# A change to a kernel

A Trainium2 kernel in raw Bass. Each change is traced through the code before it is run; then its result is given, and at the end why.

## The inputs

From the reference program:

~~~python
kernel_name = 'mk_sandwich_d1_jaxref_r4_d6cbc8'
~~~

The reference program's inputs, by name, type and shape:

~~~text
L0_attn_x: float32 [4, 1024, 256]
L0_attn_W_in: float32 [512, 256]
L0_attn_conv_w: float32 [256, 3]
L0_attn_W_x: float32 [96, 256]
L0_attn_W_dt: float32 [256, 64]
L0_attn_b_dt: float32 [256]
L0_attn_A_log: float32 [256, 16]
L0_attn_D_param: float32 [256]
L0_attn_W_C: float32 [256, 16]
L0_attn_W_out: float32 [256, 256]
L0_ffn_gate_w: float32 [8, 256]
L0_ffn_W1: float32 [8, 256, 1024]
L0_ffn_b1: float32 [8, 1024]
L0_ffn_W2: float32 [8, 1024, 256]
L0_ffn_b2: float32 [8, 256]
L0_ffn_sW1: float32 [256, 1024]
L0_ffn_sb1: float32 [1024]
L0_ffn_sW2: float32 [1024, 256]
L0_ffn_sb2: float32 [256]
~~~

## The kernel

This version passes the check below. Parts that the changes do not touch are left out, as marked.

~~~python
import concourse.bass as bass
from concourse import mybir
from contextlib import ExitStack
T, D, F, E, NB, TB = 4096, 256, 1024, 8, 4, 1024
NTOK = T // 128
ROWS = 256
NTILE = (2 * T + E * (ROWS - 1)) // ROWS
NCOL = NTILE * ROWS // 128
CI, CT, CO, CM8, CTH, CTI, CMH, CEP, CP, CR, CV = 0, 128, 256, 384, 392, 408, 448, 456, 457, 458, 586
CW = 650
class Queues:
    ENGINES = ("tensor", "vector", "scalar", "gpsimd", "sync")
    def __init__(self, sem):
        self.items = {e: [] for e in self.ENGINES}
        self.sems = {e: sem("s_" + e) for e in self.ENGINES}
        self.count = {e: 0 for e in self.ENGINES}
    def op(self, engine, fn, *after):
# ... lines 18 to 23 stand in the diff
        return (lane.sem, lane.count, lane.sem)
    def play(self, engine, eng):
        seen = {}
        for fn, after, sem, n in self.items[engine]:
            for s, value, key in after:
# ... lines 29 to 35 stand in the diff
class Ring:
    def __init__(self, bufs):
        self.bufs, self.free, self.at = bufs, [() for _ in bufs], -1
        self.held = set()
    def take(self):
        assert len(self.held) < len(self.bufs)
        self.at = (self.at + 1) % len(self.bufs)
        while self.at in self.held:
            self.at = (self.at + 1) % len(self.bufs)
        self.held.add(self.at)
        return self.at, self.bufs[self.at], self.free[self.at]
    def give(self, i, *after):
        self.held.discard(i)
        self.free[i] = after
def build(nc, x, W_inT, conv_w, W_xT, W_dtT, b_dt, A_log, D_param, W_CT, W_outT, gate_wT,
          W1, b1, W2, b2, sW1, sb1, sW2, sb2, cst, sel, out):
    f32, bf16, i32, u32 = mybir.dt.float32, mybir.dt.bfloat16, mybir.dt.int32, mybir.dt.uint32
    ALU, ACT, AX = mybir.AluOpType, mybir.ActivationFunctionType, mybir.AxisListType
    x1_d = nc.dram_tensor("x1_d", [T, D], f32, kind="Internal").ap()
    xn_d = nc.dram_tensor("xn_d", [T, D], f32, kind="Internal").ap()
    sh_d = nc.dram_tensor("sh_d", [T, D], f32, kind="Internal").ap()
    z_d = nc.dram_tensor("z_d", [2 * T, D], f32, kind="Internal").ap()
    ctx = ExitStack()
    with ctx:
        def sb(name, shape, dt=f32):
            return ctx.enter_context(nc.sbuf_tensor(name, shape, dt))
        def sem(name):
            return ctx.enter_context(nc.semaphore(name))
        lanes = {}
        def lane(name):
            if name not in lanes:
                lanes[name] = Lane(sem("l_" + name))
            return lanes[name]
        q = Queues(sem)
        op, dma = q.op, q.dma
        C = sb("C", [128, CW])
        SEL = sb("SEL", [96, 16], bf16)
        ident, tri, ones = C[:, CI:CI + 128], C[:, CT:CT + 128], C[:, CO:CO + 128]
# ... lines 74 to 76 left out
        wxz = sb("wxz", [128, 2, 512])
        wx = sb("wx", [128, 2, 176])
        wdc = sb("wdc", [80, 256])
        wout = sb("wout", [128, 2, 256])
        wg = sb("wg", [128, 2, 8])
        cw = sb("cw", [128, 2, 3])
        bdt = sb("bdt", [128, 2])
        nea = sb("nea", [128, 2, 16])
        Dp = sb("Dp", [128, 2])
        s1 = sb("s1", [128, 2, F])
        s2 = sb("s2", [128, 8, D])
        sb1t = sb("sb1t", [128, 8])
        sb2t = sb("sb2t", [128, D])
# ... lines 90 to 94 left out
        stats = sb("stats", [128, 8, 6])
        mv = sb("mv", [128, 8, 2])
        rs = sb("rs", [128, 8])
        nm = sb("nm", [128, 8])
        ARENA = 45060
        arena = sb("arena", [128, ARENA])
        at = [0]
        def cut(n):
# ... lines 103 to 109 stand in the diff
            return a.rearrange("(j p) d -> p j d", p=128)
        nT = cut(2048).rearrange("p (c t) -> p c t", c=2)
# ... lines 112 to 118 stand in the diff
        xcp = TA.rearrange("p (c t) -> p c t", c=2)
# ... lines 120 to 141 stand in the diff
            for h in range(4):
                x_t[b, h] = dma("sync", lane(f"x{h}"), lambda e, h=h: e.dma_start(
                    xnb[:, 2 * h:2 * h + 2, :], rows8(x[b])[:, 2 * h:2 * h + 2, :]), *st["TA"])
        load_x(0)
        load(C[:, :], cst)
        load(cw[:, :, :], conv_w.rearrange("(c p) k -> p c k", p=128))
        t_c = load(wxz[:, :, :], W_inT.rearrange("(c p) e -> p c e", p=128))
        z_wx = op("gpsimd", lambda e: e.memset(wx[:, :, :], 0.0))
        wxv = W_xT.rearrange("(c p) e -> p c e", p=128)
        pieces = [(0, 0, 64), (64, 80, 16)] + [(80 + 32 * g, 64, 16) for g in range(3)]
        for to, fr, n in pieces:
            t_wx = dma("sync", lane("wx"), lambda e, to=to, fr=fr, n=n: e.dma_start(
                wx[:, :, to:to + n], wxv[:, :, fr:fr + n]), z_wx)
        load(wdc[0:64, :], W_dtT, "v")
        load(wdc[64:80, :], W_CT, "v")
        load(bdt[:, :], b_dt, "v")
        load(nea[:, :, :], A_log.rearrange("(c p) n -> p c n", p=128), "v")
        load(SEL[:, :], sel, "v")
        load(Dp[:, :], D_param, "v")
        load(wout[:, :, :], W_outT.rearrange("(c p) e -> p c e", p=128), "v")
        t_v = load(wg[:, :, :], gate_wT.rearrange("(c p) e -> p c e", p=128), "v")
        load(s1[:, :, :], sW1.rearrange("(c p) f -> p c f", p=128), "s")
# ... lines 164 to 186 stand in the diff
                for c in range(2):
                    i, ps, fr = gen.take()
                    for j in range(4):
                        t = op("tensor", lambda e, j=j, c=c, h=h, ps=ps: e.transpose(
# ... lines 191 to 235 stand in the diff
                    for k in range(2):
# ... lines 237 to 248 stand in the diff
                i, ps, fr = gen.take()
                for k in range(2):
                    t = op("tensor", lambda e, sl=sl, k=k, ps=ps: e.matmul(
                        ps[0:80, :], wx[:, k, 0:80], xs[p][:, k, sl],
                        start=k == 0, stop=k == 1), *txs, t_wx, *fr)
                t = op("scalar", lambda e, sl=sl, ps=ps: e.copy(
                    dcb[p][0:80, sl], ps[0:80, :]), t, *st.get(f"dc{p}", ()))
                tdc.append(t)
                gen.give(i, t)
                yield
            r["dc"] = tdc[1]
            v, m = [], []
            for h in range(2):
                sl = slice(512 * h, 512 * h + 512)
# ... lines 263 to 282 stand in the diff
                for k in range(2):
                    tm = op("tensor", lambda e, sl=sl, k=k, ps=ps: e.matmul(
                        ps[0:96, :], wx[:, k, 80:176], xs[p][:, k, sl],
                        start=k == 0, stop=k == 1), *fr)
                tm = op("scalar", lambda e, sl=sl, ps=ps: e.copy(btmp[0][:, sl], ps[0:96, :]), tm, *cv)
# ... lines 288 to 308 stand in the diff
            t1 = op("vector", lambda e: e.tensor_copy(bst[p][0:64, :], btmp[1][0:64, :]), t)
            t = op("vector", lambda e: e.tensor_tensor(
                btmp[0][0:32, :], btmp[1][0:32, :], bst[p][0:32, :], ALU.subtract), t1)
            r["bst"] = op("vector", lambda e: e.tensor_copy(bst[p][0:32, :], btmp[0][0:32, :]), t)
            st["TA"] = (r["bst"],)
            if b + 1 < NB:
# ... lines 315 to 403 stand in the diff
                    for k in range(2):
                        t = op("tensor", lambda e, g=g, j=j, k=k, ps=ps: e.matmul(
# ... lines 406 to 438 stand in the diff
                    t = op("tensor", lambda e, j=j, k=k, ps=ps: e.matmul(
                        ps[:, 8 * j:8 * j + 8], nT[:, k, 128 * j:128 * j + 128], wg[:, k, :],
                        start=k == 0, stop=k == 1), *xt[j // 4], *fr)
            t = op("scalar", lambda e, ps=ps: e.copy(
                lg[:, 8 * b:8 * b + 8, :], ps[:, 0:64].rearrange("p (j e) -> p j e", j=8)), t)
# ... lines 444 to 450 stand in the diff
                hw = []
                for f in range(0, 8, 2):
                    i, ps, fr = gen.take()
                    for a in range(2):
                        for k in range(2):
                            t = op("tensor", lambda e, f=f + a, a=a, k=k, g=g, ps=ps: e.matmul(
                                ps[:, 256 * a:256 * a + 256], s1[:, k, 128 * f:128 * f + 128],
                                nT[:, k, 256 * g:256 * g + 256], start=k == 0, stop=k == 1), t_s, *xt, *fr)
# ... lines 459 to 468 stand in the diff
                    for f in range(8):
# ... lines 470 to 476 stand in the diff
                for j in range(2):
                    t2 = op("vector", lambda e, j=j, ps=ps, O=O: e.tensor_tensor(
                        O[:, j, :], sb2t[:, :], ps[:, 256 * j:256 * j + 256], ALU.add), t, t_s, *fo)
                gen.give(i, t2)
                o = dma("sync", lane(f"sh{io}"), lambda e, g=g, O=O: e.dma_start(
# ... lines 482 to 517 stand in the diff
        at[0] = kept
        oh_at = at[0]
        OHp = cut(2 * 4096).rearrange("p (n m) -> p n m", m=128)
        OHq = cut(2 * 32 * NCOL).rearrange("p (n m) -> p n m", m=NCOL)
        rb = cut(256 * 12)
        at3 = [0]
        def r3(n=256):
            at3[0] += n
# ... lines 526 to 528 left out
        def over_e(a):
            return a.unsqueeze(2).to_broadcast([128, NTOK, 8])
        def over_j(a):
            return a.unsqueeze(1).to_broadcast([128, NTOK, 8])
        pr, oh1, oh2, eq, M, pre, tot, inc = (r3() for _ in range(8))
        mx, z, ix, m1, m2, cnt = (r3(32) for _ in range(6))
        nt, ts, te, bs = (r3(8) for _ in range(4))
        ntb = r3(128)
        te8 = cut(NTILE * 8)
        texf = cut(NTILE)
        posi, qi, pi = (cut(64).bitcast(i32) for _ in range(3))
        posf, qf, pf = cut(64), cut(64), cut(64)
# ... lines 541 to 564 left out
        for x8 in range(8):
            t2 = dve(lambda e, x8=x8: e.tensor_tensor_scan(
# ... lines 567 to 580 left out
        t2 = dve(lambda e: e.tensor_tensor(pre, pre, inc, ALU.add), t2)
        t2 = dve(lambda e: e.tensor_tensor(pre, pre, tot, ALU.subtract), t2)
# ... lines 583 to 593 left out
        for h in range(4):
            sl = slice(16 * h, 16 * h + 16)
# ... lines 596 to 603 left out
            for n in range(16 * h, 16 * h + 16):
                t2 = op("tensor", lambda e, n=n: e.matmul(
# ... lines 606 to 608 left out
        for _ in fill:
            pass
        t = dve(lambda e: e.tensor_scalar(vt, TAB, float(2 * T), None, ALU.add), t2)
        t_v2 = dve(lambda e: e.tensor_copy(ids[:, :], vt), t)
        t_idg = dve(lambda e: e.tensor_scalar(idg[:, :], ids[:, :], T - 1, None, ALU.bitwise_and), t_v2)
        t = dve(lambda e: e.tensor_tensor(z, m1, m2, ALU.add))
        t = dve(lambda e: e.reciprocal(z, z), t)
        dve(lambda e: e.tensor_tensor(wts[:, 0, :], m1, z, ALU.mult), t)
        t_w = dve(lambda e: e.tensor_tensor(wts[:, 1, :], m2, z, ALU.mult), t)
        w1v = W1.rearrange("e (c p) f -> e p c f", p=128)
        w2v = W2.rearrange("e (c p) h -> e p c h", p=128)
        NW = 2
        ringW = Ring([(cut(2048).rearrange("p (c f) -> p c f", c=2),
                       cut(2048).rearrange("p (c h) -> p c h", c=8), cut(8), cut(256)) for _ in range(NW)])
        ringG = Ring([cut(512).rearrange("p (j d) -> p j d", j=2) for _ in range(3)])
        ringX = Ring([cut(512).rearrange("p (c t) -> p c t", c=2) for _ in range(2)])
        ringH = Ring([cut(2048).rearrange("p (f t) -> p f t", f=8) for _ in range(2)])
        ringY = Ring([cut(512).rearrange("p (j d) -> p j d", j=2) for _ in range(3)])
        pX, pH, pY = Ring(PS[0:2]), Ring(PS[3:6]), Ring(PS[6:8])
        done = [(q.sems[e], q.count[e], e) for e in ("tensor", "scalar", "vector")]
        regs = {}
        def read(i):
            def fn(e):
# ... lines 632 to 638 stand in the diff
            iw, W, fw = ringW.take()
# ... lines 640 to 648 stand in the diff
                t = dma("gpsimd", lane(f"G{ig}"), lambda e, g=g, j=j: e.indirect_dma_start(
                    g[:, j, :], None, xn_d,
                    bass.IndirectOffsetOnAxis(ap=idg[:, 2 * i + j:2 * i + j + 1].bitcast(u32), axis=0)),
                    t_idg, *fg, *last)
            G[i] = (ig, g, t)
        def turn(i):
            ig, g, t_g = G[i]
            ix_, ps, fr = pX.take()
            for c in range(2):
                for j in range(2):
                    t = op("tensor", lambda e, c=c, j=j, ps=ps, g=g: e.transpose(
                        ps[:, 256 * c + 128 * j:256 * c + 128 * j + 128], g[:, j, 128 * c:128 * c + 128],
                        ident), t_g, *done, *fr)
# ... lines 662 to 668 stand in the diff
            weights(i)
        for i in range(3):
            gather(i)
        turn(0)
        scat = []
        for i in range(NTILE):
            iw, (w1, w2, bb1, bb2), t_wt = Ws[i]
            ixs, xT, t_x = XT[i]
            ih, h, fh = ringH.take()
            hw = []
            for f in range(0, 8, 2):
                ip, ps, fr = pH.take()
                for a in range(2):
                    for k in range(2):
                        t = op("tensor", lambda e, f=f + a, a=a, k=k, ps=ps, w1=w1, xT=xT: e.matmul(
                            ps[:, 256 * a:256 * a + 256], w1[:, k, 128 * f:128 * f + 128], xT[:, k, :],
                            start=k == 0, stop=k == 1), t_x, t_wt, *fr)
                for a in range(2):
                    t2 = op("scalar", lambda e, f=f + a, a=a, ps=ps, h=h, bb1=bb1: e.activation(
                        h[:, f, :], ps[:, 256 * a:256 * a + 256], ACT.Gelu, bias=bb1[:, f:f + 1]), t, t_wt, *fh)
                    hw.append(t2)
                pH.give(ip, t2)
# ... lines 691 to 693 left out
            ip, ps, fr = pY.take()
# ... lines 695 to 701 left out
            for j in range(2):
                t2 = op("vector", lambda e, j=j, ps=ps, y=y, bb2=bb2: e.tensor_tensor(
# ... lines 704 to 726 left out
        def load_l(b):
            il, (XX, S), fl = Lb[b]
            rows = slice(TB * b, TB * (b + 1))
            dma("sync", lane(f"L{il}"), lambda e, rows=rows, S=S: e.dma_start(
                S, rows8(sh_d[rows, :])), *done, *R[b]["sh"], *fl)
            Lb[b] += (dma("sync", lane(f"L{il}"), lambda e, rows=rows, XX=XX: e.dma_start(
                XX, rows8(x1_d[rows, :])), *R[b]["stored"], *fl),)
        for b in range(3):
            load_l(b)
        for b in range(NB):
            if b == 3:
                Lb[b] = ringL.take()
                load_l(b)
            il, (XX, S), fl, t_l = Lb[b]
            sw = []
            for g in range(4):
                iz, Z, fz = ringZ.take()
                for k in range(2):
                    r0 = T * k + TB * b + 256 * g
                    t_z = dma("scalar" if k else "sync", lane(f"Z{iz}"), lambda e, k=k, Z=Z, r0=r0: e.dma_start(
                        Z[k], rows8(z_d[r0:r0 + 256, :])), *scat, *last, *fz)
                for j in range(2 * g, 2 * g + 2):
                    n = 8 * b + j
                    for k in range(2):
                        t = dve(lambda e, j=j, n=n, k=k, S=S, Z=Z: e.scalar_tensor_tensor(
                            S[:, j, :], Z[k][:, j % 2, :], wts[:, k, n:n + 1], S[:, j, :], ALU.mult, ALU.add),
# ... lines 753 to 759 stand in the diff
                t = dve(lambda e, XX=XX, S=S, sl=sl: e.tensor_tensor(
                    XX[:, sl, :], XX[:, sl, :], S[:, sl, :], ALU.add), w[4 * h + 3], t_l)
                outs.append(dma("sync", lane(f"out{h}"), lambda e, b=b, XX=XX, sl=sl: e.dma_start(
                    rows8(out[b])[:, sl, :], XX[:, sl, :]), t))
            ringL.give(il, *outs)
        block = ctx.enter_context(nc.Block())
        @block.tensor
        def _(eng):
            q.play("tensor", eng)
        @block.vector
        def _(eng):
            q.play("vector", eng)
        @block.scalar
        def _(eng):
            q.play("scalar", eng)
        @block.gpsimd
        def _(eng):
            q.play("gpsimd", eng)
        @block.sync
        def _(eng):
            q.play("sync", eng)
            for ln in lanes.values():
                eng.wait_ge(ln.sem, ln.count)
def kernel(**inputs):
# ... lines 784 to 809 left out
    A, Fp = "L0_attn_", "L0_ffn_"
# ... lines 811 to 828 left out
~~~

## The check

Each version is built for the chip and then run in the instruction-level simulator with its race detector on. The run must end, and the outputs must be finite and agree with the reference within bounds. A version can fail by a data race, a semaphore race, a deadlock, NaN or inf, wrong values, a read of memory that it has not written, or a refusal by the build. The simulator fills memory that was never written with NaN and refuses most reads of bytes that still belong to an earlier tile. The race detector takes semaphore waits and drains, with what follows from them, as order. Queue order serves between TensorE's matmuls and transposes, except in the row-tile case below; on another engine it does not order a compute instruction's write after an earlier compute instruction's read, whatever the distance. It also counts as data races, when nothing orders them, two engines on one PSUM bank and 32-partition quadrant, reads included; two matmuls from different row tiles of one tiling mode into one bank and quadrant; and two Pool instructions in which different Q7 cores both read or both write the same 16 partitions, the cores being counted from each operand's start partition. A wait on an engine's compute instruction covers its earlier compute instructions. Most reads of SBUF or PSUM bytes last written under another tensor's name are refused, padding included.

## Change 1, to the kernel above

~~~diff
--- before.py
+++ after.py
@@ -18,6 +18,8 @@
         self.count[engine] += 1
         self.items[engine].append((fn, after, self.sems[engine], 1))
         return (self.sems[engine], self.count[engine], engine)
+    def bare(self, engine, fn, *after):
+        self.items[engine].append((fn, after, None, 0))
     def dma(self, engine, lane, fn, *after):
         lane.count += 16
         self.items[engine].append((fn, after, lane.sem, 16))
@@ -29,7 +31,9 @@
                 if seen.get(key, 0) < value:
                     eng.wait_ge(s, value)
                     seen[key] = value
-            fn(eng).then_inc(sem, n)
+            i = fn(eng)
+            if sem:
+                i.then_inc(sem, n)
 class Lane:
     def __init__(self, sem):
         self.sem, self.count = sem, 0
@@ -103,7 +107,8 @@
             at[0] += n
             assert at[0] <= ARENA, at[0]
             return arena[:, at[0] - n:at[0]]
-        PS = [ctx.enter_context(nc.psum_tensor(f"ps{i}", [128, 512], f32)) for i in range(8)]
+        PSUM = ctx.enter_context(nc.psum_tensor("psum", [128, 8 * 512], f32))
+        PS = [PSUM[:, 512 * i:512 * i + 512] for i in range(8)]
         def load(dst, src, name="w"):
             return dma("sync", lane(name), lambda e: e.dma_start(dst, src))
         def rows8(a):
@@ -112,7 +117,7 @@
         hT = cut(2048).rearrange("p (f t) -> p f t", f=8)
         ringO = Ring([cut(512).rearrange("p (j d) -> p j d", j=2) for _ in range(2)])
         kept = at[0]
-        X = cut(2048).rearrange("p (j d) -> p j d", j=8)
+        ringX1 = Ring([cut(512).rearrange("p (j d) -> p j d", j=2) for _ in range(2)])
         TA = cut(2052)
         TBb = cut(2048)
         xnb = TA[:, 0:2048].rearrange("p (j d) -> p j d", j=8)
@@ -120,22 +125,23 @@
         btmp = [TA[0:96, 0:1024], TA[0:96, 1024:2048]]
         xnT = TBb.rearrange("p (c t) -> p c t", c=2)
         spt = xnT
-        dbl = [[cut(2048).rearrange("p (c t) -> p c t", c=2) for _ in range(2)] for _ in range(3)]
-        xs, dts, us = dbl
+        xs, dts = [[cut(2048).rearrange("p (c t) -> p c t", c=2) for _ in range(2)] for _ in range(2)]
+        us = cut(2048).rearrange("p (c t) -> p c t", c=2)
         zsl = [cut(2048).rearrange("p (j d) -> p j d", j=8) for _ in range(2)]
         dcb = [cut(1024) for _ in range(2)]
         bst = [cut(512).bitcast(bf16) for _ in range(2)]
-        ringA = Ring([cut(1024) for _ in range(2)])
+        ringA = Ring([cut(1024) for _ in range(4)])
         ringB = Ring([cut(1024) for _ in range(2)])
-        ringS = Ring([cut(1024) for _ in range(5)])
+        ringS = Ring([cut(1024) for _ in range(6)])
         PA, PB = cut(2048), cut(2048)
         yb = PA.rearrange("p (c t) -> p c t", c=2)
+        nb = PA.rearrange("p (j d) -> p j d", j=8)
         gb = PB.rearrange("p (j d) -> p j d", j=8)
         Cs = cut(1024)
         gen = Ring(PS[6:8])
-        bbr = Ring([PS[0:2], PS[2:4]])
-        ssum = PS[4:6]
-        st = {"ln": (), "TA": (), "TB": (), "PA": (), "PB": (), "hT": (), "Cs": (), "X": (), "nT": ()}
+        bbr = Ring([PSUM[:, 0:1024], PSUM[:, 1024:2048]])
+        ssum = PSUM[:, 2048:3072]
+        st = {"ln": (), "TA": (), "TB": (), "PA": (), "PB": (), "hT": (), "Cs": (), "nT": (), "u": [(), ()]}
         R = {}
         x_t = {}
         def load_x(b):
@@ -164,23 +170,27 @@
         load(s2[:, :, :], sW2.rearrange("(c p) h -> p c h", p=128), "s")
         load(sb1t[:, :], sb1, "s")
         t_s = load(sb2t[:, :], sb2.unsqueeze(0).to_broadcast([128, D]), "s")
+        def exp_ln():
+            q.bare("scalar", lambda e: e.preload_act_table_set("natural_log_exp_and_others"))
+        exp_ln()
         t_ea = op("scalar", lambda e: e.activation(nea[:, :, :], nea[:, :, :], ACT.Exp), t_v)
         t_nea = op("vector", lambda e: e.tensor_scalar(
             nea[:, :, :], nea[:, :, :], -1.0, None, ALU.mult), t_ea)
-        def layernorm(src, dst, *ready):
+        def layernorm(src, dst, w, *ready):
             for j in range(8):
                 t = op("vector", lambda e, j=j: e.bn_stats(stats[:, j, :], src(j)), *ready[j])
             for j in range(8):
                 t = op("vector", lambda e, j=j: e.bn_aggr(mv[:, j, :], stats[:, j, :]), t, *st["ln"])
             t = op("vector", lambda e: e.tensor_scalar(rs[:, :], mv[:, :, 1], eps, None, ALU.add), t)
             t = op("gpsimd", lambda e: e.tensor_tensor(rs[:, :], rs[:, :], mhalf, ALU.pow), t)
+            yield
             t = op("vector", lambda e: e.scalar_tensor_tensor(
                 nm[:, :], mv[:, :, 0], -1.0, rs[:, :], ALU.mult, ALU.mult), t)
-            w = [op("scalar", lambda e, j=j: e.activation(
-                dst(j), src(j), ACT.Identity, bias=nm[:, j:j + 1], scale=rs[:, j:j + 1]), t)
-                for j in range(8)]
+            for j in range(8):
+                w.append(op("scalar", lambda e, j=j: e.activation(
+                    dst(j), src(j), ACT.Identity, bias=nm[:, j:j + 1], scale=rs[:, j:j + 1]), t))
             st["ln"] = (w[-1],)
-            return w
+            yield
         def transposed(src, dst, after, free, w):
             for h in range(2):
                 w.append([])
@@ -191,45 +201,41 @@
                             ps[:, 128 * j:128 * j + 128], src(4 * h + j)[:, 128 * c:128 * c + 128],
                             ident), t_c, after[4 * h + j], *fr)
                     t = op("scalar", lambda e, c=c, h=h, ps=ps: e.copy(
-                        dst[:, c, 512 * h:512 * h + 512], ps[:, :]), t, *free)
+                        dst[:, c, 512 * h:512 * h + 512], ps), t, *free)
                     gen.give(i, t)
                     w[h].append(t)
                     yield
-        def prep(b):
-            p = b % 2
-            r = R[b] = {}
-            w = layernorm(lambda j: xnb[:, j, :], lambda j: xnb[:, j, :],
-                          *[(x_t[b, j // 2], t_c) for j in range(8)])
-            yield
-            xt = []
+        def prep_a(b):
+            r = R[b] = {"xt": [], "a": []}
+            w, xt, a = [], r["xt"], r["a"]
+            yield from layernorm(lambda j: xnb[:, j, :], lambda j: xnb[:, j, :], w,
+                                 *[(x_t[b, j // 2], t_c) for j in range(8)])
             yield from transposed(lambda j: xnb[:, j, :], xnT, w, st["TB"], xt)
-            a = [op("gpsimd", lambda e: e.memset(xcp[:, :, 0:1], 0.0), xt[1][1]),
-                 op("gpsimd", lambda e: e.memset(xcp[:, :, 1025:1026], 0.0), xt[1][1])]
-            cv, txs = [], []
+            a += [op("gpsimd", lambda e: e.memset(xcp[:, :, 0:1], 0.0), xt[1][1]),
+                  op("gpsimd", lambda e: e.memset(xcp[:, :, 1025:1026], 0.0), xt[1][1])]
             for c in range(2):
                 for h in range(2):
                     i, ps, fr = gen.take()
                     for k in range(2):
                         t = op("tensor", lambda e, c=c, h=h, k=k, ps=ps: e.matmul(
-                            ps[:, :], wxz[:, k, 128 * c:128 * c + 128],
+                            ps, wxz[:, k, 128 * c:128 * c + 128],
                             xnT[:, k, 512 * h:512 * h + 512], start=k == 0, stop=k == 1), *xt[h], *fr)
                     t = op("scalar", lambda e, c=c, h=h, ps=ps: e.copy(
-                        xcp[:, c, 1 + 512 * h:513 + 512 * h], ps[:, :]), t, xt[1][1])
+                        xcp[:, c, 1 + 512 * h:513 + 512 * h], ps), t, xt[1][1])
                     gen.give(i, t)
                     a.append(t)
                     yield
-                t = op("vector", lambda e, c=c: e.tensor_scalar(
+        def prep_b(b):
+            p, r = b % 2, R[b]
+            xt, a = r["xt"], r["a"]
+            cv, txs = [], []
+            def conv(c):
+                t = op("vector", lambda e: e.tensor_scalar(
                     xs[p][:, c, :], xcp[:, c, 1:1025], cw[:, c, 1:2], None, ALU.mult), *a, *st.get(f"xs{p}", ()))
-                t = op("vector", lambda e, c=c: e.scalar_tensor_tensor(
+                t = op("vector", lambda e: e.scalar_tensor_tensor(
                     xs[p][:, c, :], xcp[:, c, 0:1024], cw[:, c, 0:1], xs[p][:, c, :], ALU.mult, ALU.add), t)
-                t = op("vector", lambda e, c=c: e.scalar_tensor_tensor(
-                    xs[p][:, c, :], xcp[:, c, 2:1026], cw[:, c, 2:3], xs[p][:, c, :], ALU.mult, ALU.add), t)
-                cv.append(t)
-            yield
-            for c in range(2):
-                txs.append(op("scalar", lambda e, c=c: e.activation(
-                    xs[p][:, c, :], xs[p][:, c, :], ACT.Silu), cv[c]))
-            r["xs"] = txs[1]
+                cv.append(op("vector", lambda e: e.scalar_tensor_tensor(
+                    xs[p][:, c, :], xcp[:, c, 2:1026], cw[:, c, 2:3], xs[p][:, c, :], ALU.mult, ALU.add), t))
             for g in range(4):
                 i, ps, fr = gen.take()
                 for j in range(2):
@@ -237,12 +243,19 @@
                         t = op("tensor", lambda e, g=g, j=j, k=k, ps=ps: e.matmul(
                             ps[:, 256 * j:256 * j + 256], xnT[:, k, 128 * (2 * g + j):128 * (2 * g + j) + 128],
                             wxz[:, k, 256:512], start=k == 0, stop=k == 1), *xt[1], *fr)
-                z = op("scalar", lambda e, g=g, ps=ps: e.activation(
-                    zsl[p][:, 2 * g:2 * g + 2, :], ps[:, :], ACT.Silu), t, *st.get(f"zs{p}", ()))
+                z = op("scalar", lambda e, g=g, ps=ps: e.copy(
+                    zsl[p][:, 2 * g:2 * g + 2, :], ps), t, *st.get(f"zs{p}", ()))
                 gen.give(i, z)
+                if g % 2 == 0:
+                    conv(g // 2)
                 yield
-            r["zs"] = z
             st["TB"] = (t,)
+            for c in range(2):
+                txs.append(op("scalar", lambda e, c=c: e.activation(
+                    xs[p][:, c, :], xs[p][:, c, :], ACT.Silu), cv[c]))
+            r["xs"] = txs[1]
+            r["zs"] = op("scalar", lambda e: e.activation(zsl[p], zsl[p], ACT.Silu), z)
+            exp_ln()
             tdc, tb = [], []
             for h in range(2):
                 sl = slice(512 * h, 512 * h + 512)
@@ -263,20 +276,18 @@
                 for c in range(2):
                     i, ps, fr = gen.take()
                     t = op("tensor", lambda e, c=c, sl=sl, ps=ps: e.matmul(
-                        ps[:, :], wdc[0:64, 128 * c:128 * c + 128], dcb[p][0:64, sl],
+                        ps, wdc[0:64, 128 * c:128 * c + 128], dcb[p][0:64, sl],
                         start=True, stop=True), tdc[h], t_v, *fr)
                     u = op("scalar", lambda e, c=c, sl=sl, ps=ps: e.activation(
-                        dts[p][:, c, sl], ps[:, :], ACT.Relu, bias=bdt[:, c:c + 1]),
+                        dts[p][:, c, sl], ps, ACT.Relu, bias=bdt[:, c:c + 1]),
                         t, *st.get(f"dt{p}", ()))
-                    a = op("scalar", lambda e, c=c, sl=sl, ps=ps: e.activation(
-                        spt[:, c, sl], ps[:, :], ACT.Abs, bias=bdt[:, c:c + 1]), t, *st["TB"])
-                    gen.give(i, u, a)
-                    v.append(a)
+                    t = op("scalar", lambda e, c=c, sl=sl, ps=ps: e.activation(
+                        spt[:, c, sl], ps, ACT.Abs, bias=bdt[:, c:c + 1]), t, *st["TB"])
+                    gen.give(i, u, t)
+                    v.append(t)
                     m.append(u)
                 yield
-            for c in range(2):
-                t = op("scalar", lambda e, c=c: e.activation(
-                    spt[:, c, :], spt[:, c, :], ACT.Exp, scale=-1.0), *v)
+            t = op("scalar", lambda e: e.activation(spt, spt, ACT.Exp, scale=-1.0), *v)
             for h in range(2):
                 sl = slice(512 * h, 512 * h + 512)
                 i, ps, fr = gen.take()
@@ -288,21 +299,11 @@
                 gen.give(i, tm)
                 tb.append(tm)
                 yield
-            lnw = []
-            for c in range(2):
-                lnw.append(op("scalar", lambda e, c=c: e.activation(
-                    spt[:, c, :], spt[:, c, :], ACT.Ln, bias=1.0), t))
-            td = []
-            for c in range(2):
-                td.append(op("vector", lambda e, c=c: e.scalar_tensor_tensor(
-                    dts[p][:, c, :], spt[:, c, :], 1e-5, dts[p][:, c, :], ALU.add, ALU.add), lnw[c], *m))
-            r["dt"] = td[1]
-            st["TB"] = (td[1],)
-            ue = "vector" if b == 0 else "gpsimd"
-            for c in range(2):
-                t = op(ue, lambda e, c=c: e.tensor_tensor(
-                    us[p][:, c, :], dts[p][:, c, :], xs[p][:, c, :], ALU.mult), td[c], r["xs"], *st.get(f"u{p}", ()))
-            r["u"] = t
+            t = op("scalar", lambda e: e.activation(spt, spt, ACT.Ln, bias=1.0), t)
+            yield
+            r["dt"] = op("vector", lambda e: e.scalar_tensor_tensor(
+                dts[p], spt, 1e-5, dts[p], ALU.add, ALU.add), t, *m)
+            st["TB"] = (r["dt"],)
             yield
             t = op("vector", lambda e: e.tensor_copy(bst[p][0:96, :], btmp[0]), *tb, *st.get(f"bst{p}", ()))
             t = op("vector", lambda e: e.tensor_tensor(btmp[1], btmp[0], bst[p][0:96, :], ALU.subtract), t)
@@ -315,89 +316,108 @@
                 load_x(b + 1)
             yield
         GROUP = 4
+        def scaled(b, c, engine):
+            r, p = R[b], b % 2
+            r["u", c] = op(engine, lambda e: e.tensor_tensor(
+                us[:, c, :], dts[p][:, c, :], xs[p][:, c, :], ALU.mult), r["dt"], r["xs"], *st["u"][c])
+        Y = []
+        def yout():
+            b, c, t_sum, t_cs = Y.pop()
+            p, r = b % 2, R[b]
+            t = op("vector", lambda e: e.tensor_tensor(yb[:, c, :], Cs, ssum, ALU.mult), t_sum, t_cs, *st["PA"])
+            st["ssum"] = st["Cs"] = (t,)
+            t = op("vector", lambda e: e.scalar_tensor_tensor(
+                yb[:, c, :], xs[p][:, c, :], Dp[:, c:c + 1], yb[:, c, :], ALU.mult, ALU.add), t, r["xs"])
+            if c == 1:
+                r["y"] = t
+                st[f"xs{p}"] = (t, r["u", 0], r["u", 1])
+        AHEAD, LAG = 3, 2
         def main(b):
             p, r = b % 2, R[b]
-            nxt = {}
+            bb_of, a_of, due = {}, {}, []
             def spread(k):
                 i, bb, fr = bbr.take()
+                n = k % 16
                 for h in range(2):
-                    n = k % 16
-                    t = op("tensor", lambda e, h=h, bb=bb, n=n: e.matmul(
-                        bb[h][:, :], SEL[:, n:n + 1].to_broadcast([96, 128]),
+                    t = op("tensor", lambda e, h=h: e.matmul(
+                        bb[:, 512 * h:512 * h + 512], SEL[:, n:n + 1].to_broadcast([96, 128]),
                         bst[p][0:96, 512 * h:512 * h + 512], start=True, stop=True), r["bst"], t_v, *fr)
-                nxt[k] = (i, bb, t)
+                bb_of[k] = (i, bb, t)
+                st[f"bst{p}"] = (t,)
+            def decay(k):
+                i, A, fr = ringA.take()
+                c, n = k // 16, k % 16
+                t = op("scalar", lambda e: e.activation(
+                    A, dts[p][:, c, :], ACT.Exp, scale=nea[:, c, n:n + 1]), r["dt"], t_nea, *fr)
+                a_of[k] = (i, A, t)
+                st[f"dt{p}"] = (t, r["u", 0], r["u", 1]) if k == 31 else ()
+            def add(S, n, i, t):
+                for h in range(2):
+                    t2 = op("tensor", lambda e, h=h: e.matmul(
+                        ssum[:, 512 * h:512 * h + 512], ident, S[:, 512 * h:512 * h + 512],
+                        start=n == GROUP - 1, stop=n == 15), t, *st.get("ssum", ()))
+                ringS.give(i, t2)
+                return t2
             spread(0)
-            wait = []
-            for c in range(2):
-                free = st.get("ssum", ())
-                def add(S, n, is_, t):
+            for k in range(AHEAD):
+                decay(k)
+            for k in range(32):
+                c, n = k // 16, k % 16
+                if k == 6:
+                    scaled(b, 1, "gpsimd")
+                if k + AHEAD < 32:
+                    decay(k + AHEAD)
+                if k < 31:
+                    spread(k + 1)
+                i, bb, t_b = bb_of[k]
+                ib, Bx, fb = ringB.take()
+                t = op("vector", lambda e, bb=bb, Bx=Bx, c=c: e.tensor_tensor(
+                    Bx, us[:, c, :], bb, ALU.mult), t_b, r["u", c], *fb)
+                bbr.give(i, t)
+                st["u"][c] = (t,)
+                i_s, S, fs = ringS.take()
+                ia, A, t_a = a_of[k]
+                t_sc = op("vector", lambda e, A=A, Bx=Bx, S=S: e.tensor_tensor_scan(
+                    S, A, Bx, 0.0, ALU.mult, ALU.add), t_a, t, *fs)
+                ringA.give(ia, t_sc)
+                ringB.give(ib, t_sc)
+                if n == 4 and Y:
+                    yout()
+                if due and due[0][0] <= k:
+                    t_sum = add(*due.pop(0)[1])
+                    if not due and n == LAG - 1:
+                        Y.append((b, c - 1, t_sum, t_cs))
+                if n % GROUP == 0:
+                    S0, i0, t_p = S, i_s, t_sc
+                else:
+                    t_p = op("gpsimd", lambda e, S=S, S0=S0: e.tensor_tensor(S0, S0, S, ALU.add), t_p, t_sc)
+                    ringS.give(i_s, t_p)
+                if n % GROUP == GROUP - 1:
+                    due.append((k + LAG, (S0, n, i0, t_p)))
+                if n == 6:
                     for h in range(2):
-                        t2 = op("tensor", lambda e, h=h: e.matmul(
-                            ssum[h][:, :], ident, S[:, 512 * h:512 * h + 512],
-                            start=n == GROUP - 1, stop=n == 15), t, *free)
-                    ringS.give(is_, t2)
-                    return t2
-                for n in range(16):
-                    k = 16 * c + n
-                    if k < 31:
-                        spread(k + 1)
-                    ia, A, fa = ringA.take()
-                    t_a = op("scalar", lambda e, A=A, c=c, n=n: e.activation(
-                        A, dts[p][:, c, :], ACT.Exp, scale=nea[:, c, n:n + 1]), r["dt"], t_nea, *fa)
-                    i, bb, t_b = nxt[k]
-                    ib, Bx, fb = ringB.take()
-                    for h in range(2):
-                        t = op("vector", lambda e, h=h, bb=bb, Bx=Bx, c=c: e.tensor_tensor(
-                            Bx[:, 512 * h:512 * h + 512], us[p][:, c, 512 * h:512 * h + 512],
-                            bb[h][:, :], ALU.mult), t_b, r["u"], *fb)
-                    bbr.give(i, t)
-                    is_, S, fs = ringS.take()
-                    t_sc = op("vector", lambda e, A=A, Bx=Bx, S=S: e.tensor_tensor_scan(
-                        S, A, Bx, 0.0, ALU.mult, ALU.add), t_a, t, *fs)
-                    ringA.give(ia, t_sc)
-                    ringB.give(ib, t_sc)
-                    if wait:
-                        t_sum = add(*wait.pop())
-                    if n % GROUP == 0:
-                        S0, i0, t_p = S, is_, t_sc
-                    else:
-                        t_p = op("gpsimd", lambda e, S=S, S0=S0: e.tensor_tensor(S0, S0, S, ALU.add), t_p, t_sc)
-                        ringS.give(is_, t_p)
-                    if n % GROUP == GROUP - 1:
-                        wait.append((S0, n, i0, t_p))
-                    if n == 4:
-                        for h in range(2):
-                            i2, ps, fr = gen.take()
-                            sl = slice(512 * h, 512 * h + 512)
-                            t = op("tensor", lambda e, c=c, sl=sl, ps=ps: e.matmul(
-                                ps[:, :], wdc[64:80, 128 * c:128 * c + 128], dcb[p][64:80, sl],
-                                start=True, stop=True), r["dc"], *fr)
-                            t_cs = op("scalar", lambda e, sl=sl, ps=ps: e.copy(
-                                Cs[:, sl], ps[:, :]), t, *st["Cs"])
-                            gen.give(i2, t_cs)
-                            st[f"dc{p}"] = (t,)
-                    if n < 15:
-                        yield
-                t_sum = add(*wait.pop())
-                for h in range(2):
-                    sl = slice(512 * h, 512 * h + 512)
-                    t = op("vector", lambda e, sl=sl, c=c, h=h: e.tensor_tensor(
-                        yb[:, c, sl], Cs[:, sl], ssum[h][:, :], ALU.mult), t_sum, t_cs, *st["PA"])
-                st["ssum"] = (t,)
-                st["Cs"] = (t,)
-                t = op("vector", lambda e, c=c: e.scalar_tensor_tensor(
-                    yb[:, c, :], xs[p][:, c, :], Dp[:, c:c + 1], yb[:, c, :], ALU.mult, ALU.add), t, r["xs"])
-                if c == 1:
-                    r["y"] = t
-                    st[f"xs{p}"] = (t, r["u"])
-                    st[f"dt{p}"] = (t_a, r["u"])
-                    st[f"u{p}"] = (t_sc,)
-                    st[f"bst{p}"] = (t_b,)
+                        i2, ps, fr = gen.take()
+                        sl = slice(512 * h, 512 * h + 512)
+                        t = op("tensor", lambda e, c=c, sl=sl, ps=ps: e.matmul(
+                            ps, wdc[64:80, 128 * c:128 * c + 128], dcb[p][64:80, sl],
+                            start=True, stop=True), r["dc"], *fr)
+                        t_cs = op("scalar", lambda e, sl=sl, ps=ps: e.copy(Cs[:, sl], ps), t, *st["Cs"])
+                        gen.give(i2, t_cs)
+                        st[f"dc{p}"] = (t,)
                 yield
+            while due:
+                t_sum = add(*due.pop(0)[1])
+            Y.append((b, 1, t_sum, t_cs))
         def post(b):
             p, r = b % 2, R[b]
-            t_x = dma("sync", lane("X"), lambda e: e.dma_start(X, rows8(x[b])), *st["X"])
             gt = []
+            def gated(g, i, ps, t):
+                t = op("vector", lambda e: e.tensor_tensor(
+                    gb[:, 2 * g:2 * g + 2, :], zsl[p][:, 2 * g:2 * g + 2, :],
+                    ps.rearrange("p (j d) -> p j d", j=2), ALU.mult), t, r["zs"], *st["PB"])
+                gen.give(i, t)
+                gt.extend([t, t])
+            held = None
             for g in range(4):
                 i, ps, fr = gen.take()
                 for j in range(2):
@@ -406,33 +426,37 @@
                             ps[:, 256 * j:256 * j + 256], yb[:, k, 128 * (2 * g + j):128 * (2 * g + j) + 128],
                             wout[:, k, :], start=k == 0, stop=k == 1), r["y"], *fr)
                 st["PA"] = (t,)
-                t = op("vector", lambda e, g=g, ps=ps: e.tensor_tensor(
-                    gb[:, 2 * g:2 * g + 2, :], zsl[p][:, 2 * g:2 * g + 2, :],
-                    ps[:, :].rearrange("p (j d) -> p j d", j=2), ALU.mult), t, r["zs"], *st["PB"])
-                gen.give(i, t)
-                gt += [t, t]
+                if held:
+                    gated(*held)
+                held = (g, i, ps, t)
                 yield
-            st[f"zs{p}"] = (t,)
-            w = layernorm(lambda j: gb[:, j, :], lambda j: gb[:, j, :], *[(t,) for t in gt])
-            yield
+            gated(*held)
+            st[f"zs{p}"] = (gt[-1],)
+            w = []
+            yield from layernorm(lambda j: gb[:, j, :], lambda j: gb[:, j, :], w, *[(t,) for t in gt])
             ta = []
             for h in range(4):
                 sl = slice(2 * h, 2 * h + 2)
-                ta.append(op("gpsimd", lambda e, sl=sl: e.tensor_tensor(
-                    X[:, sl, :], X[:, sl, :], gb[:, sl, :], ALU.add), w[2 * h + 1], t_x))
+                ix, X1, fx = ringX1.take()
+                t_x = dma("sync", lane(f"X{ix}"), lambda e, X1=X1, sl=sl: e.dma_start(
+                    X1, rows8(x[b])[:, sl, :]), *fx)
+                ta.append(op("gpsimd", lambda e, sl=sl, X1=X1: e.tensor_tensor(
+                    gb[:, sl, :], X1, gb[:, sl, :], ALU.add), w[2 * h + 1], t_x))
+                ringX1.give(ix, ta[-1])
             o1 = dma("sync", lane("x1"), lambda e: e.dma_start(
-                rows8(x1_d[TB * b:TB * (b + 1), :]), X), ta[3])
+                rows8(x1_d[TB * b:TB * (b + 1), :]), gb), ta[3])
             yield
-            w = layernorm(lambda j: X[:, j, :], lambda j: gb[:, j, :], *[(ta[j // 2],) for j in range(8)])
+            w = []
+            yield from layernorm(lambda j: gb[:, j, :], lambda j: nb[:, j, :], w,
+                                 *[(ta[j // 2], *st["PA"]) for j in range(8)])
+            st["PB"] = (o1, w[7])
             o2 = dma("sync", lane("xn"), lambda e: e.dma_start(
-                rows8(xn_d[TB * b:TB * (b + 1), :]), gb), w[7])
+                rows8(xn_d[TB * b:TB * (b + 1), :]), nb), w[7])
             r["stored"] = (o1, o2)
-            st["X"] = (o1, w[7])
-            yield
             xt = []
-            yield from transposed(lambda j: gb[:, j, :], nT, w, st["nT"], xt)
+            yield from transposed(lambda j: nb[:, j, :], nT, w, st["nT"], xt)
             r["nT"] = xt
-            st["PB"] = (o2, xt[1][1])
+            st["PA"] = (o2, xt[1][1])
             i, ps, fr = gen.take()
             for j in range(8):
                 for k in range(2):
@@ -444,7 +468,7 @@
             gen.give(i, t)
             r["lg"] = t
             yield
-        def shared(b):
+        def shared(b, direct=False):
             r = R[b]
             for g in range(4):
                 xt = r["nT"][g // 2]
@@ -459,10 +483,14 @@
                     st["nT"] = (t,)
                     for a in range(2):
                         t = op("scalar", lambda e, f=f + a, a=a, ps=ps: e.activation(
-                            hT[:, f, :], ps[:, 256 * a:256 * a + 256], ACT.Gelu, bias=sb1t[:, f:f + 1]),
-                            t, *st["hT"])
+                            hT[:, f, :], ps[:, 256 * a:256 * a + 256], ACT.Gelu if direct else ACT.Identity,
+                            bias=sb1t[:, f:f + 1]), t, *st["hT"])
                         hw.append(t)
                     gen.give(i, t)
+                    yield
+                if not direct:
+                    hw = [op("scalar", lambda e: e.activation(hT, hT, ACT.Gelu), t)] * 8
+                    exp_ln()
                     yield
                 i, ps, fr = gen.take()
                 for j in range(2):
@@ -470,7 +498,7 @@
                         t = op("tensor", lambda e, j=j, f=f, ps=ps: e.matmul(
                             ps[:, 256 * j:256 * j + 256], hT[:, f, 128 * j:128 * j + 128], s2[:, f, :],
                             start=f == 0, stop=f == 7), hw[f], *fr)
-                        if (f, j) in ((3, 0), (7, 0), (3, 1)):
+                        if f % 4 == 3:
                             yield
                 st["hT"] = (t,)
                 io, O, fo = ringO.take()
@@ -482,36 +510,50 @@
                     rows8(sh_d[TB * b + 256 * g:TB * b + 256 * g + 256, :]), O), t2)
                 ringO.give(io, o)
                 r.setdefault("sh", []).append(o)
-                yield
         def chain(*gens):
             for g in gens:
                 yield from g
-        def weave(front, steps, side, total):
+        def part(side, n):
+            for _ in range(n):
+                next(side, None)
+        NA, NBB, NPOST, NSH = 10, 12, 15, 36
+        YAT = 5
+        for _ in chain(prep_a(0), prep_b(0)):
+            pass
+        scaled(0, 0, "vector")
+        for b in range(NB):
+            early = prep_a(b + 1) if b + 1 < NB else iter(())
+            late, total = [], 0
+            if b:
+                late.append(post(b - 1))
+                total += NPOST
+            if b + 1 < NB:
+                late.append(prep_b(b + 1))
+                total += NBB
+            if b:
+                late.append(shared(b - 1))
+                total += NSH
+            late = chain(*late)
             done = 0
-            for s, _ in enumerate(front):
-                while done * steps < total * (s + 1):
-                    done += 1
-                    next(side, None)
-            for _ in side:
-                pass
-        NPREP, NPOST, NSH = 22, 12, 32
-        for _ in prep(0):
-            pass
-        for b in range(NB):
-            side, total = [], 0
-            if b:
-                side += [post(b - 1), shared(b - 1)]
-                total += NPOST + NSH
+            for k, _ in enumerate(main(b)):
+                if k < YAT:
+                    part(early, NA // YAT)
+                    continue
+                if k == YAT:
+                    part(early, 99)
+                want = -(-total * (k + 1 - YAT) // (32 - YAT))
+                part(late, want - done)
+                done = want
+            part(late, 99)
             if b + 1 < NB:
-                side.append(prep(b + 1))
-                total += NPREP
-            weave(main(b), 32, chain(*side), total)
+                scaled(b + 1, 0, "vector")
+        yout()
         for _ in post(NB - 1):
             pass
         last = [(q.sems[e], q.count[e], e) for e in q.ENGINES if q.count[e]]
         for b in range(NB):
             last += list(R[b]["stored"])
-        fill = shared(NB - 1)
+        fill = shared(NB - 1, direct=True)
         def filler(n):
             for _ in range(n):
                 next(fill, None)
@@ -632,7 +674,7 @@
                 regs[i] = e.value_load(texp[0:1, i:i + 1], min_val=0, max_val=E - 1)
                 return e.dma_start(Ws[i][1][0], w1v[bass.ds(regs[i], 1)].squeeze(0))
             return fn
-        def part(i, n, src):
+        def piece(i, n, src):
             return lambda e: e.dma_start(Ws[i][1][n], src(regs[i]))
         Ws, G, XT = {}, {}, {}
         def weights(i):
@@ -640,9 +682,9 @@
             Ws[i] = (iw, W)
             ln = lane(f"W{iw}")
             dma("sync", ln, read(i), t_ex, *fw, *last)
-            dma("sync", ln, part(i, 1, lambda v: w2v[bass.ds(v, 1)].squeeze(0)))
-            dma("sync", ln, part(i, 2, lambda v: b1[bass.ds(v, 1)].squeeze(0)))
-            Ws[i] += (dma("sync", ln, part(i, 3, lambda v: b2[bass.ds(v, 1)].to_broadcast([128, D]))),)
+            dma("sync", ln, piece(i, 1, lambda v: w2v[bass.ds(v, 1)].squeeze(0)))
+            dma("sync", ln, piece(i, 2, lambda v: b1[bass.ds(v, 1)].squeeze(0)))
+            Ws[i] += (dma("sync", ln, piece(i, 3, lambda v: b2[bass.ds(v, 1)].to_broadcast([128, D]))),)
         def gather(i):
             ig, g, fg = ringG.take()
             for j in range(2):
@@ -662,7 +704,7 @@
             ringG.give(ig, t)
             ixs, xT, fx = ringX.take()
             t_x = op("vector", lambda e, ps=ps, xT=xT: e.tensor_copy(
-                xT, ps[:, :].rearrange("p (c t) -> p c t", c=2)), t, *fx)
+                xT, ps.rearrange("p (c t) -> p c t", c=2)), t, *fx)
             pX.give(ix_, t_x)
             XT[i] = (ixs, xT, t_x)
         for i in range(min(NW, NTILE)):
@@ -753,7 +795,9 @@
                             t_z, t_l, t_w, *([t] if k else []))
                     sw.append((t,))
                 ringZ.give(iz, t)
-            w = layernorm(lambda j, S=S: S[:, j, :], lambda j, S=S: S[:, j, :], *sw)
+            w = []
+            for _ in layernorm(lambda j, S=S: S[:, j, :], lambda j, S=S: S[:, j, :], w, *sw):
+                pass
             outs = []
             for h in range(2):
                 sl = slice(4 * h, 4 * h + 4)
~~~

### Trace

1. Hunks in order.
- `Queues.bare` and `if sem:` add an instruction without an increment.
- `PSUM` becomes one tensor of 8 × 512 fp32; `PS[i]` are slices of it.
- `X` becomes `ringX1` (2 × 512). `us` is single. `ringA` has 4, `ringS` 6. `nb` aliases `yb` in `PA`. `bbr` and `ssum` become two-bank slices.
- `exp_ln` preloads a table set. `layernorm` becomes a generator filling `w`.
- `prep` splits into `prep_a` and `prep_b`; Silu is batched, and Exp, Ln and the dt add are merged.
- `scaled` and `yout` move work out of `prep` and `main`; `main` gains lookahead `AHEAD=3` and `LAG=2`.
- `post` holds a PSUM buffer over a yield and writes the second norm to `nb`.
- `shared` writes Identity, then Gelu in place. The weave is rewritten. `part` becomes `piece` later on.

2. Space, in fp32 words. `nT` 2048, `hT` 2048, `ringO` 1024: 5120, which is `kept`. `ringX1` 1024, `TA` 2052, `TBb` 2048: 10244. `xs` and `dts` 8192: 18436. `us` 2048: 20484. `zsl` 4096: 24580. `dcb` 2048, `bst` 1024: 27652. `ringA` 4096: 31748. `ringB` 2048: 33796. `ringS` 6144: 39940. `PA` and `PB` 4096: 44036. `Cs` 1024: 45060. In bytes this is 180240 against 180240, and `assert at[0] <= ARENA` holds by equality. PSUM is 16 KiB per partition, the whole memory.

3. Operands. `Bx, us[:, c, :], bb` has one PSUM input spanning two banks. The Trainium skill says a VectorE instruction may take one PSUM tensor input, and that trn2 can read several banks in one instruction. `yout` reads `ssum` likewise. Every matmul output stays in one bank: `bb[:, 512 * h:512 * h + 512]`. The copy of `ps` (128×512) into `zsl[p][:, 2g:2g+2, :]` has the same element count as the activation it replaces. The pages do not show whether `copy` tests shapes; a small risk remains.

4. Can a deadlock arise? Each `after` token comes from an item already recorded, so the recorded order satisfies all waits; the bare preload has none. Ring assertions: `ringA` holds 3 before `k=0`, 4 after `decay(3)`, then one is given, so each later take sees 3. At `k=28` `decay(31)` is last. `bbr` holds 1, takes one, gives one. `ringS` at `k=9` holds the old S0, the new S0 and S: three of six.

5. `gen` has two buffers. `post` keeps one over a yield through `held = (g, i, ps, t)`. At `k=5` the weave takes ceil(63/27)=3 steps, so one buffer is held when `k=6` in `main` takes the other, gives it and takes it again. The next `post` step takes the second before `gated(*held)` gives the first: two, never three. `shared` also holds one, but `late` is a chain, so not together with `post`. The Cs matmul starts at row 64, a different row tile; its `*fr` waits on a reader that itself waited for the earlier matmul, and the next user waits on `t_cs`.

6. Group sums. `due` entries: `k=3`→5, 7→9, 11→13, 15→17, then 21, 25, 29, 33. At `k=17`, `n=1`, the list empties and `(b, 0, t_sum, t_cs)` is queued, with `t_cs` from `k=6`. At `k=20` `yout` reads `ssum` and sets `st["ssum"]`; the first add of `c=1` is at `k=21` and waits for it. At `k=22` Cs is rewritten behind `st["Cs"]`. The `k=31` group goes out in `while due`, and its `yout` runs at `k=4` of the next block, ahead of that block's add at `k=5`. At `k=1` `due` is empty, so no false queueing.

7. Does `nb` collide with `yb`? `yout` for `c=0` at `k=20` of main(b) writes `PA` with `*st["PA"]`. `post(b-1)` must have set its final `st["PA"] = (o2, xt[1][1])` by then. `post` has 4+2+1+2+4+1=14 yields. Steps done by the end of `k=19` are ceil(63·15/27)=35, or ceil(51·15/27)=29 in the last block. So it is set. The other direction: `nb` is written by ScalarE after `bn_stats` waits `*st["PA"]`, the last `wout` matmul, and that token reaches ScalarE through the VectorE and GpSimd chain. Closed both ways.

8. Does `post(b-1)` find `r["y"]`? It is set at `k=4` before the yield; `late` starts at `k=5`. The same `yout` sets `st["xs{p}"]`, needed by `conv` in `prep_b(b+1)`, of the same parity. It includes both `r["u", c]`, recorded by then.

9. Single `us`. `scaled(b, 1, "gpsimd")` at `k=6` waits `st["u"][1]`, the previous block's `k=31` product, and is first read at `k=16` behind `r["u", c]`. `scaled(b+1, 0)` follows main(b) and waits the `k=15` product. `decay(31)` runs at `k=28`, after `r["u", 1]` exists, so `st["dt{p}"]` is complete before `prep_b(b+2)`. The empty value left for earlier `k` is never consumed, as `prep_b(b+1)` uses the other parity.

10. `TA` and `TBb`. `st["TB"] = (t,)` follows the z loop; `conv` has its own `t`, so this is the last z matmul, and Abs into `spt` waits it. Exp waits `*v`, Ln waits that `t` (the B loop uses `tm`), the dt add waits Ln and `*m`. `prep_a(b+1)` waits `r["dt"]`. The btmp copy waits `*cv`, both convolutions.

11. Shared norm buffers. `prep_a` ends by `k=5`, before `post` begins, so no two norms interleave. `bn_aggr` waits `st["ln"]`. A new `bn_stats` overwrites `stats` read by an old `bn_aggr`, but the `nm` instruction between waits GpSimd, which waited VectorE past that read.

12. DMA lanes. `X{ix}` reuse waits `fx`, an add that waited the former load. `x1`: the next `o1` depends on `gated`, which waits `st["PB"]` holding the former `o1`. `xn`: the next `o2` depends on `yout`, which waits the former `o2`. No two are in flight on one of these lanes.

13. `shared`: Gelu waits the last Identity, and all `hw` point at Gelu. Yields are 9·4=36. `zsl` Silu waits the last copy `z`. The preload writes no tensor; the compiler places loads before functions from another set, as the Trainium skill states, so Silu and Gelu after it keep their tables. Closures bind through defaults or through per-call locals, as in `spread`, `decay`, `add`, `yout` and `gated`.

14. Weighing: no fault is found. The riskiest new access is `nb` sharing `PA` with `yb`, closed by `st["PA"] = (o2, xt[1][1])` being recorded before `k=20`. What remains is builder acceptance of the preload and the copy's shape. The forecast is a pass.

Verdict before the run: it passes the check (chance of passing: 85 in 100).

### Result

The version passed the check.

## Why change 1 passed

A near version failed with a semaphore race:

~~~text
SemaphoreRace: PE (I-110) waits for semaphore $102 s_scalar >= 23, which can be met by Activation (I-5575) (incremented it to 21), Activation (I-5577) (incremented it to 22), Activation (I-5579) (incremented it to 23) and also by Activation (I-5575) (incremented it to 21), Activation (I-5577) (incremented it to 22), Activation (I-5584) (incremented it to 26): on hardware the wait may pass after either.
~~~

From that version to this one:

~~~diff
--- before.py
+++ after.py
@@ -19,4 +19,6 @@
         self.items[engine].append((fn, after, self.sems[engine], 1))
         return (self.sems[engine], self.count[engine], engine)
+    def bare(self, engine, fn, *after):
+        self.items[engine].append((fn, after, None, 0))
     def dma(self, engine, lane, fn, *after):
         lane.count += 16
@@ -30,5 +32,7 @@
                     eng.wait_ge(s, value)
                     seen[key] = value
-            fn(eng).then_inc(sem, n)
+            i = fn(eng)
+            if sem:
+                i.then_inc(sem, n)
 class Lane:
     def __init__(self, sem):
@@ -168,5 +172,5 @@
         t_s = load(sb2t[:, :], sb2.unsqueeze(0).to_broadcast([128, D]), "s")
         def exp_ln():
-            return op("scalar", lambda e: e.preload_act_table_set("natural_log_exp_and_others"))
+            q.bare("scalar", lambda e: e.preload_act_table_set("natural_log_exp_and_others"))
         exp_ln()
         t_ea = op("scalar", lambda e: e.activation(nea[:, :, :], nea[:, :, :], ACT.Exp), t_v)
~~~

The easiest break is the count on `s_scalar`. A wait of 23 must mean that the first 23 counted ScalarE instructions are done.

In the near version `exp_ln` used `op`, so each preload incremented `s_scalar`. Counted from the code: preload 1, `t_ea` 2, norm 3–10, transpose copies 11–14, `xcp` copies 15–18, z copies 19–22, Silu of `xs` 23 and 24, Silu of `zsl` 25, preload 26. So I-5584, "incremented it to 26", is the preload, and I-5579 is the first Silu. The waiting I-110 is likely the first `wx[:, k, 0:80]` matmul, which takes `*txs`.

The message shows that the preload's increment can stand in for the Silu's, so the matmul could read `xs` too early. The rule, from the message: a counted wait must not be reachable by a later increment that is ordered neither after the wait nor after the increments that the wait counts.

`self.items[engine].append((fn, after, None, 0))` and `if sem:` remove that increment; only activations and copies in the printed code then raise `s_scalar`. The Trainium skill calls a table load an ACT-engine instruction and ScalarE's queue strict FIFO. Whether a chip would show the race is not run.

The trace in hindsight. Steps 4 to 10, on rings, shared buffers and group sums, decided it. The arena recounts to 45060 words, `post` to 14 yields, `shared` to 36, and the weave to 35 and 29 steps by the end of `k=19`.

The gap is the semaphore. Step 1 notes "an instruction without an increment" and step 13 says that the preload "writes no tensor" and that later functions keep their tables; no step asks why it must not count, so step 14 ranks `nb` as riskiest and misses the near fault.

Step 3's doubt about the shapes of `copy`, and step 14's about the preload, rested on unseen builder behaviour; the pass settles both for the build.

To carry over. When a table preload is added to an engine whose semaphore counts completions, check whether it increments that semaphore: here its increment could meet a wait meant for an earlier activation.
